# A change to a kernel

A Trainium2 kernel in raw Bass. Each change is traced through the code before it is run; then its result is given, and at the end why.

## The inputs

From the reference program:

~~~python
kernel_name = 'mk_adaln_d2_jaxref_r4_410e2c'
~~~

The reference program's inputs, by name, type and shape:

~~~text
L0_attn_x: float32 [8, 512, 256]
L0_attn_W_qkv: float32 [768, 256]
L0_attn_b_qkv: float32 [768]
L0_attn_W_out: float32 [256, 256]
L0_attn_b_out: float32 [256]
L0_ffn_cn_w1: float32 [256, 256]
L0_ffn_cn_b1: float32 [256]
L0_ffn_cn_w2: float32 [256, 128]
L0_ffn_cn_b2: float32 [128]
L0_ffn_cn_w3: float32 [128, 64]
L0_ffn_cn_b3: float32 [64]
L0_ffn_cn_w4: float32 [64, 1]
L0_ffn_cn_b4: float32 [1]
L0_ffn_gc_w1: float32 [256, 128]
L0_ffn_gc_b1: float32 [128]
L0_ffn_gc_w2: float32 [128, 64]
L0_ffn_gc_b2: float32 [64]
L0_ffn_gc_w3: float32 [64, 1]
L0_ffn_gc_b3: float32 [1]
L0_ffn_adaptive_range: float32 [1]
L0_c: float32 [8, 256]
L0_wmod: float32 [256, 1536]
L1_attn_W_qkv: float32 [3072, 256]
L1_attn_W_out: float32 [256, 512]
L1_ffn_gate_w: float32 [8, 256]
L1_ffn_w1: float32 [8, 256, 1024]
L1_ffn_w2: float32 [8, 1024, 256]
L1_c: float32 [8, 256]
L1_wmod: float32 [256, 1536]
~~~

## The kernel

This version passes the check below. Parts that the changes do not touch are left out, as marked.

~~~python
from itertools import chain, islice
import concourse.bass as bass
from concourse import mybir
F32 = mybir.dt.float32
BF16 = mybir.dt.bfloat16
I32 = mybir.dt.int32
U32 = mybir.dt.uint32
ALU = mybir.AluOpType
ACT = mybir.ActivationFunctionType
AX = mybir.AxisListType
P = 128
B, T, D = 8, 512, 256
NT = T // P
KC = D // P
EPS = 1e-5
H0, HD0, LB = 16, 16, 64
NBLK = T // LB
NR = P // 32
H1, HD1 = 8, 64
NHP = H1 // 2
CH1 = H1 * HD1
UNIT_TILES = ((0, 1), (2,), (3,))
NV = len(UNIT_TILES)
NU = NHP * NV
TILE_AT = (0, P, 0, 0)
WIDTH = (3 * P, 3 * P, 4 * P)
E, F = 8, 1024
FC = F // P
CAP = 2 * T // E
NQ = B // 2
FIRST = 4
BIG = 1e30
CYCLES = 3
SA, CA, GA, SB, CB, GB = (KC * i for i in range(6))
NMOD = 6 * KC
ROWS = [[GA], [GA, GB]]
GROUPS = [(0, 6), (6, 2)]
GROUP_ROWS = [slice(0, 6 * E), slice(64, 64 + 2 * E)]
HEAD = """
    0silu:0 0x0:0 0cols:0 0stats:0 0mod_load:0 0norm:0 0spare:0 0wqkv_load:0 0turn_c:0 1stats:0 1x0:0 0feat:0 0cols:1
    0setup:0 1norm:0 0mod_load:1 0rows:0 0kq:0 0kq:1 0turn_c:1 0clear:0 1feat:0 0spare:1 0sc0:0 0sc0:1 0wt0:0 0wt0:1
    1kq:0 1kq:1 1bias0:0 1silu:0 0v:0 1v:1 1mod_load:0 0tp0:1 0tp0:0 0setup0:0 0sc0:2 0bias0:0 1sc0:0 1mod_load:1 0v:1
    1v:0 0wt0:2 0tp0:2 0tp0:3 0sc0:3 1cols:0 0pv0:0 0tp0:5 1wt0:0 0tp0:4 0wt0:3 0pv0:1 1sc0:1 1turn_c:0 0spare:2 0pv0:2
    0tp0:7 0tp0:6 1tp0:0 1tp0:1 1wt0:1 1sc0:2 0pv0:3 0ga0_load:0 1sc0:3 1wt0:2 1tp0:2 1tp0:3 1wt0:3 0spare:3 1pv0:0
    0out0:0 1cols:1 1pv0:1 0out0:1 1tp0:4 0w0_load:0 1tp0:5 1tp0:7 0stats:1 1tp0:6 1pv0:2 0spare:4 1pv0:3 0feat:1
    0norm:1 1out0:0 0cn1:0 0gc:0 1out0:1 0sums:0 0cn2:0 0twist:0 1ga0_load:0 0gc:1 0cn3:0 1stats:1 1norm:1 0gc:2
    0w1_load:0 0cn4:0 0spare:5 1feat:1 0cn1:1 0spare:6 0spare:7 0cn2:1 0cn3:1 0cn4:1 1gc:0 1rows:0 0cn1:2 0spare:8
    1turn_c:1 1cn1:0 0cn2:2 0tables:0 0cn3:2 0spare:9 0cn4:2 0gate0:0 1twist:0 1cn2:0 0fin0:0 0spare:10 1gc:1 0stats:2
    1cn3:0 1gc:2 0norm:2 1cn4:0 0spare:11 0mix_t:0 0feat:2 0join:0.0 0join:1.0 2stats:0 0spare:12 1cn1:1 0proj:0.2
    1cn2:1 0vc:2 1cn3:1 0join:0.1 2bias0:0 0turn_vu:0 2norm:0 0join:0.2 2feat:0 0join:0.3 1cn4:1 1cn1:2 2kq:0 2kq:1
    1cn2:2 0look:0.0 0term:0 0look:0.1 2sc0:0 0look:0.2 2sc0:1 2v:0 2v:1 1cn3:2 2wt0:0 2wt0:1 0vc:1 0join:1.1 2tp0:0
    2tp0:1 2sc0:2 0join:1.2 1cn4:2 2pv0:0 0join:1.3 2tp0:3 2tp0:2 0proj:1.2 2wt0:2 2sc0:3 0w:0.0 0w:0.1 2ga0_load:0
    2pv0:1 0su:1 1gate0:0 2tp0:5 0turn_vu:1 2tp0:4 2x0:0 0su:0 2wt0:3 0sw:0 0look:1.0 0sw:1 2pv0:2 0sc:0 0look:1.1
    2tp0:6 2tp0:7 0su:2 1fin0:0 0weigh:0 0w:1.0 2pv0:3 0sc:1 0term:1 0sw:2 0sc:2 0look:1.2 0turn:0 2out0:0 0weigh:1
    2out0:1 0vc:0 0su:3 0vc:3 0join:2.0 0su:4 2stats:1 2norm:1 2feat:1 0attend:0 0sw:3 1stats:2 0sw:4 2cn1:0 2gc:0 0sc:3
    0weigh:2 0turn:1 2cn2:0 2twist:0 2gc:1 0attend:1 2cn3:0 1norm:2 0w:1.1 2gc:2 2cn4:0 0su:5 1feat:2 2cn1:1 0proj:2.2
    0join:2.1 0turn_vu:2 0weigh:3 2cn2:1 0turn:2 0join:2.2 0sw:5 0attend:2 2cn3:1 0join:2.3 0turn:3 0look:2.0 0look:2.1
    0sc:4 0sc:5 0term:2 2cn4:1 0weigh:4 0look:2.2 2cn1:2 0proj:3.3 0o_out:0 0proj:3.1 0proj:3.0 0proj:3.2 2cn2:2 0w:2.0
    0w:2.1 0weigh:5 2cn3:2 0attend:3 0turn:4 2cn4:2 0su:6 0su:7 0sw:6 0sw:7 0attend:4 2gate0:0 0look:3.0 0sc:6 0su:8
    0turn:5 0turn_vu:3 2fin0:0 0weigh:6 0term:3 0look:3.1 0sw:8 0sc:7 0attend:5 0w:3.0 0turn:6 0weigh:7 2stats:2 0su:9
    0w:3.1 0o_out:1 0attend:6 0sw:9 0look:3.2 0sc:8 2norm:2 0weigh:8 0proj:3.4 0turn:7 0su:10 0sw:10 0sc:9 0sc:10
    0attend:7 0turn:8 0su:11 0weigh:9 0sw:11 0o_out:2 0attend:8 2feat:2 0weigh:10 0turn:9 0sc:11 0attend:9 0turn:10
"""
PERIOD = """
# ... lines 65 to 78 left out
LAST = """
# ... lines 80 to 123 left out
def place_of(text):
    return tuple(int(x) for x in text.split(".")) if "." in text else int(text)
def written(table):
    for item in table.split():
        step, place = item.split(":")
        yield step[1:], int(step[0]), place_of(place)
def period(b):
    for item in PERIOD.split():
        step, place = item.lstrip("+-").split(":")
        batch = b + {"+": 2, "-": -1}.get(item[0], 0)
        if batch >= 0:
            yield step, batch, place_of(place)
def choose_steps(group):
    for i in range(CAP // 8):
        yield "top", group, i
    yield "rank", group, 0
    yield "pos", group, 0
def expert_units():
    units = []
    for n in range(E + FIRST):
        e = n % E
        if n < FIRST:
            pairs = range(NQ - 1)
        elif n < E:
            pairs = range(NQ)
        else:
            pairs = [NQ - 1]
        units += [(e, q, n) for q in pairs]
    return units
UNITS = expert_units()
NUNIT = len(UNITS)
LAST_OF = [max(m for m in range(NUNIT) if UNITS[m][2] == n) for n in range(E + FIRST)]
NBUF = 2
ENDS_FROM = 4
NSEVEN = E + FIRST - 1
KEPT = NSEVEN - E
FIRST_LATE = min(m for m in range(NUNIT) if UNITS[m][1] == NQ - 1)
def seven(m):
    return m < NUNIT and UNITS[m][2] < NSEVEN
def ends_in_seven(m):
    return seven(m) and UNITS[m][2] >= ENDS_FROM
def new_ends(m):
    return m < NUNIT and ends_in_seven(m) and UNITS[m][2] != UNITS[m - 1][2]
def buffer_of(m):
    return (m - FIRST_ENDS) % 2 if m >= FIRST_ENDS else 0
def half_of(m, n):
    return 1 - n if seven(m) else n
def new_load(m):
    return seven(m) and UNITS[m][2] != UNITS[m - 1][2]
def kept_at(n):
    return LAST_OF[n] - 1
def brought_at(n):
    return LAST_OF[n - 1]
FIRST_ENDS = min(m for m in range(NUNIT) if ends_in_seven(m))
def slot(n):
    return n % NBUF if n <= E else (NBUF, 1, 0)[n - E - 1]
def laps(n):
    return sum(1 for x in range(n + 1) if slot(x) == slot(n))
def refills(n):
    later = [x for x in range(n + 1, E + FIRST) if slot(x) == slot(n)][:1]
    return later + ([E + 1] if n == E - 2 else [])
# ... lines 185 to 199 left out
    first = "seven" if seven(m) else "hidden"
# ... lines 201 to 237 left out
PRODUCTS = {"feat": KC, "kq": 2, "v": 1, "sc0": 2, "tp0": 1, "pv0": 1, "setup0": 1, "out0": 1, "gc": 1, "twist": KC,
# ... lines 239 to 241 left out
SEVEN = (1, 1, 1, 0)
ENDS = (2, 1, 0, 0)
NJOIN = 3
JOINED = B - 2
JOIN = (1, 1, 1, 0)
def joined(b, hp):
    return b < JOINED and hp < NJOIN
def join_banks(at, b, hp):
    return at["join", b, (hp, 0), 0], at["join", b, (hp, 1), 0], at["join", b, (hp, 2), 0]
def products(step, b, n):
    if step == "cn1":
        return KC if n == 0 else 0
    if step == "seven":
        return SEVEN[n]
    if step == "join":
        return JOIN[n[1]]
    if step == "ends":
        return ENDS[n]
    return PRODUCTS.get(step, 0)
def released(step, b, n, i):
    if step == "join" and n[1] < 2:
        return step, b, (n[0], 3 - n[1])
    if step == "su":
        return "sw", b, n
    if step == "seven" and n < 2:
        return step, b, 3 - n
    if step == "ends" and n == 0:
        return step, b, 2 + i
    return step, b, n
# ... lines 271 to 275 left out
    for step, b, n in order:
# ... lines 277 to 283 left out
def seven_banks(at, m):
    return at["seven", m, 0, 0], at["seven", m, 1, 0], at["seven", m, 2, 0]
def ends_banks(at, m):
    return at["ends", m, 0, 0], at["ends", m, 0, 1], at["ends", m, 1, 0]
def woff(t):
    return (None, 0, 2 * P, 5 * P)[t]
class Arena:
    def __init__(self, nc, at, end):
        self.nc, self.at, self.end = nc, (at + 31) // 32 * 32, end
    def __call__(self, name, shape, dtype=F32):
        size = 2 if dtype == BF16 else 4
        for n in shape[1:]:
            size *= n
        t = self.nc.alloc_sbuf_tensor_at(name, shape, dtype, offset=self.at)
        self.at += (size + 31) // 32 * 32
        assert self.at <= self.end, (name, self.at, self.end)
        return t
class Norm:
    def __init__(self, sb, name):
        self.stats = sb(name + "_stats", [P, NT, 6])
        self.mv = sb(name + "_mv", [P, NT, 2])
        self.rstd = sb(name + "_rstd", [P, NT])
        self.xn = sb(name + "_xn", [P, NT, D])
class Constants:
    def __init__(self, sb):
        self.ident = sb("ident", [P, P])
        self.iota_i = sb("iota_i", [P, P], I32)
        self.iota = sb("iota", [P, P])
        self.tok_i = sb("tok_i", [P, 1], I32)
        self.tile_i = sb("tile_i", [P, NT], I32)
        self.parity = sb("parity", [P, 2])
        self.group = sb("group", [P, P // HD0])
        self.strip = sb("strip", [P, NR])
        self.row = sb("row", [P, 2])
        self.sign = sb("sign", [P, 1])
        self.power = sb("power", [P, NT])
class Modulation:
    def __init__(self, keep, sb, layer, w, rsize):
        n = f"m{layer}"
        self.w, self.rsize = w, rsize
        self.cols = keep(n + "cols", [P, B, NMOD])
        self.cT = sb(n + "cT", [P, KC, B])
        self.th = sb(n + "th", [P, KC, B])
        self.sil = sb(n + "sil", [P, KC, 4, B])
        self.size = sb(n + "size", [P, B, NMOD])
        self.raw = [sb(f"{n}raw{part}", [P, WIDE[part]]) for part in range(2)]
        self.rows = sb(n + "rows", [P, WIDE[1]])
class Block0:
    def __init__(self, sb):
        self.wqkv = sb("wqkv0", [P, KC, 3 * D])
# ... lines 334 to 345 left out
        self.b1 = sb("cb1", [P, KC])
# ... lines 347 to 359 left out
class First:
    def __init__(self, nc, name, x, ga, norm, hT, early, sb):
        self.x, self.ga, self.norm, self.hT = x, ga, norm, hT
# ... lines 363 to 387 left out
        self.sem = {n: nc.alloc_semaphore(n + name) for n in FIRST_SEMAPHORES}
# ... lines 389 to 395 left out
        self.norm = Norm(sb, "n1")
# ... lines 397 to 413 left out
        self.wqkv = sb("wqkv1", [P, KC, 6 * CH1])
# ... lines 415 to 437 left out
    def look(self, j):
        at = (0, P, 0, 3 * P)[j]
        return self.looks[j // 2][:, :, at:at + (j + 1) * P]
def sum_of(b1, hp, i):
    at = 3 * hp + i
    return b1.mixed[at // 4][:, at % 4, :, :]
def pair_of(b1, kk, first, hp):
    return b1.wqkv[:, kk, first * CH1:(first + 2) * CH1].rearrange("p (j c) -> p j c", j=2)[:, :, hp * P:(hp + 1) * P]
class Experts:
# ... lines 447 to 451 left out
        self.part = over("part", [P, 3, P])
        self.w2 = [sb(f"ew2{i}", [P, FC, D]) for i in range(NBUF)]
        self.w1.append(over_s("ew1c", [P, KC, F]))
        self.w2.append(over_s("ew2c", [P, FC, D]))
        self.gb = sb("gbe", [P, B, D])
        self.pick = [sb(f"pick{i}", [P, 2, NT, P], BF16) for i in range(2)]
        self.rows = [sb(f"xrows{i}", [P, D]) for i in range(4)]
        self.xin = [sb(f"xin{i}", [P, KC, 2, P]) for i in range(2)]
        self.xt = sb("xint", [P, 4, P])
        self.h1 = [sb("h1", [P, FC, 2 * P]), over_vc("h1b", [P, FC, 2 * P])]
        self.y = [sb(f"y{i}", [P, D]) for i in range(3)]
        self.gate = sb("gates", [P, NUNIT, 2])
        self.index = sb("indices", [P, NUNIT, 2], U32)
        self.token = sb("token", [P, 2, 2])
SEMAPHORES = [
    "const_pool", "const_dve", "wqkv_in", "w0_in", "w1_in", "setup_dve", "setup_pool", "zeroed",
    "c_in0", "c_in1", "wm_in00", "wm_in01", "wm_in10", "wm_in11", "mod_th", "mod_sil", "mod_col", "mod_row", "rows_out0", "rows_out1",
    "bv_ready",
    "look_half", "look_ready", "term_ready", "w_first", "w_zero", "th", "masked", "exp", "inverse", "weighted", "attended", "o",
    "x1_in", "ga1_in", "x2_mid", "x2_out", "xn_out", "stats_t", "mv_t", "rstd_t", "xn_t", "gate_step", "gate_exp",
    "probs_ready", "rows_in", "top", "left", "rank",
    "summed", "reloaded", "mixed_t", *(f"{n}{hp}" for n in ("join", "join_read", "join_first", "join_fifth", "join_fifth_read") for hp in range(3)), "mixed_w", "kept", *(f"brought{n}" for n in range(KEPT)), "mixed_x", "fifth", "fifth_read", "mixed_ends", "mixed_h", "tail", "tail_copied", "tail_read", "y_done", "chain", "chain_read", "first_read", "sevened", "gb_in", "sel", "picked", "indexed", "fetched0", "fetched1", "fetched2", "fetched3", "added0", "added1",
]
FIRST_SEMAPHORES = [
    "x0_in", "ga0_in", "x1_out", "stats", "mv", "rstd", "xn", "x0_bias", "mx0", "exp0", "all0", "ri0", "weighted0", "x0_mid",
    "gf_base", "cycle", "activated", "combined", "h_next", "h_gated",
]
def state_of(b):
    return 1 if b == 1 else 0
def lap_of(b):
    return b - 1 if b > 1 else 0
def before(b):
    return b - 1 if b > 2 else 0
class Kit:
    def __init__(self, nc, d):
# ... lines 487 to 490 left out
        self.sem = {n: nc.alloc_semaphore(n) for n in SEMAPHORES}
        self.full = [nc.alloc_semaphore(f"full{i}") for i in range(8)]
        self.drained = [nc.alloc_semaphore(f"drained{i}") for i in range(8)]
        self.weights_in = [nc.alloc_semaphore(f"weights_in{i}") for i in range(NBUF + 1)]
        self.banks = [nc.alloc_psum_tensor(f"bank{i}", [P, 512], F32) for i in range(8)]
# ... lines 496 to 501 left out
        self.b1 = Block1(low)
        middle = low.at
        self.b0, b1 = Block0(low), self.b1
        x, ga, norm, hT = low("x0", [P, NT, D]), low("ga0", [P, D]), Norm(low, "n0"), low("hT0", [P, KC, T])
        self.first = [First(nc, "a", x, ga, norm, hT, low, low),
                      First(nc, "b", b1.x, b1.ga, b1.norm, b1.hT[0], Arena(nc, b1.early_at, b1.late_at),
                            Arena(nc, b1.late_at, middle))]
        b1.hT.append(low("hT1b", [P, KC, T]))
        b1.mixed += [low("sums_b", [P, 4, 2, P]), Arena(nc, b1.pos_at, b1.pos_at + 4 * 2 * P)("sums_c", [P, 1, 2, P])]
        b1.hx = low("hx", [P, 4, T // 2])
# ... lines 512 to 519 left out
N_POOL_CONST = 15
COLS = ((0, 2 * KC), (2 * KC, NMOD))
SPARE = (17, 3, 5, 8, 13, 13, 15, 10, 7, 4, 5, 25, 10)
QUARTERS = [slice(32 * q, 32 * q + 32) for q in range(4)]
WIDE = [(hi - lo) * P // 4 for lo, hi in COLS]
HALVES = (slice(0, HD1), slice(HD1, 2 * HD1))
def tensor_engine(k):
    te, s, c_, b0, b1, ex, at = k.nc.tensor, k.sem, k.const, k.b0, k.b1, k.ex, k.at
    full, drained, banks = k.full, k.drained, k.banks
    te.wait_ge(s["const_pool"], 2)
    for step, b, n in k.order:
        f, lap = k.first[state_of(b)], lap_of(b)
        if step == "cols":
            te.wait_ge(s["const_pool"], N_POOL_CONST)
            w, sil = k.mod[b].w, k.mod[b].sil
            i, nth = at[step, b, n, 0]
# ... lines 536 to 555 left out
        elif step == "setup0":
            i, nth = at[step, b, n, 0]
            te.wait_ge(s["w0_in"], 16 * N_W0)
            te.wait_ge(s["bv_ready"], 1)
            te.wait_ge(drained[i], nth - 1)
# ... lines 561 to 574 left out
        elif step == "kq":
            if n == 0:
                if b == 0:
                    te.wait_ge(s["wqkv_in"], 48)
                for c in range(KC):
                    i, nth = at["feat", b, 0, c]
# ... lines 581 to 643 left out
        elif step == "out0":
            if n == 0:
                if b == 0:
                    te.wait_ge(s["setup_dve"], N_SETUP)
                i, nth = at["pv0", b, NBLK // 2 - 1, 0]
                te.wait_ge(drained[i], nth)
# ... lines 650 to 739 left out
                               b1.wqkv[:, kk, 5 * CH1:6 * CH1], start=(kk == 0), stop=(kk == KC - 1))
            mm.then_inc(full[i], 1)
        elif step == "join":
            hp, part = n
            c = b
            (i1, n1), (i2, n2), (i3, n3) = join_banks(at, b, hp)
            hT, hx, half = b1.hT[(b + 1) % 2], b1.hx, T // 2
            def both(bank, left, right, first, last):
                for j in range(2):
                    mm = te.matmul(banks[bank][:, j * half:(j + 1) * half], left[:, j, :], right, start=first and (last or j == 0),
                                   stop=True, skip_group_check=not last)
                return mm
            if part == 0:
                if hp == 0:
                    if b == 0:
                        te.wait_ge(s["w1_in"], 48)
                        te.wait_ge(s["summed"], 1 + 4 * NJOIN)
                    for kk in range(KC):
                        i, nth = at["feat", b, 2, kk]
                        te.wait_ge(drained[i], nth)
                te.wait_ge(drained[i1], n1 - 1)
                both(i1, pair_of(b1, 0, 3, hp), hT[:, 0, 0:half], True, False).then_inc(s[f"join{hp}"], 1)
            elif part == 1:
                te.wait_ge(s["mixed_t"], 4 * (b + 1))
                te.wait_ge(drained[i2], n2 - 1)
                both(i2, sum_of(b1, hp, 0), hx[:, 0, :], True, True).then_inc(s[f"join_fifth{hp}"], 1)
                te.wait_ge(s[f"join_first{hp}"], c + 1)
                both(i1, sum_of(b1, hp, 1), hx[:, 1, :], False, False).then_inc(s[f"join{hp}"], 1)
            elif part == 2:
                te.wait_ge(drained[i3], n3 - 1)
                both(i3, sum_of(b1, hp, 2), hT[:, 1, half:T], True, True).then_inc(full[i3], 1)
# ... lines 771 to 960 left out
        elif step == "index":
# ... lines 962 to 965 left out
            if b == 0:
                te.wait_ge(s["const_dve"], 1)
            for h in range(2):
                if b < NQ - 1 or b == FIRST_LATE:
# ... lines 970 to 999 left out
        elif step == "seven":
# ... lines 1001 to 1003 left out
            def product(bank, left, right):
                for g in range(FC // 2):
                    mm = te.matmul(banks[bank][:, g * P:(g + 1) * P], left[:, g * P:(g + 1) * P], right,
                                   start=True, stop=True)
                return mm
            def chained(left, right, first):
                for g in range(FC // 2):
                    mm = te.matmul(banks[i1][:, g * P:(g + 1) * P], left[:, g * P:(g + 1) * P], right,
                                   start=first and g == 0, stop=True, skip_group_check=True)
                return mm
# ... lines 1014 to 1021 left out
            elif n == 1:
# ... lines 1023 to 1025 left out
                te.wait_ge(drained[i2], n2 - 1)
                product(i2, sums[:, 0, :], xt[:, 0, :]).then_inc(s["fifth"], 1)
                te.wait_ge(s["first_read"], b + 1)
                chained(sums[:, 1, :], xt[:, 1, :], False).then_inc(s["chain"], 1)
            elif n == 2:
                te.wait_ge(drained[i3], n3 - 1)
                product(i3, sums[:, 2, :], xin[:, 1, 1, :]).then_inc(full[i3], 1)
                te.wait_ge(s["chain_read"], 2 * b + 1)
                chained(w1[:, 0, F // 2:F], xt[:, 2, :], False).then_inc(s["chain"], 1)
# ... lines 1035 to 1039 left out
        elif step == "ends":
# ... lines 1041 to 1043 left out
            tops, lows, left, right = range(FC // 2), range(FC // 2, FC), slice(0, P), slice(P, 2 * P)
            def summed(bank, rows, cols, first, last):
                for g in range(FC // 2):
                    mm = te.matmul(banks[bank][:, 0:P], rows(g), cols(g), start=first and g == 0, stop=last or g == FC // 2 - 1,
                                   skip_group_check=True)
                return mm
            if n == 0:
                te.wait_ge(s["mixed_h"], 4 * nth_ends + 1)
                te.wait_ge(s["mixed_ends"], 4 * (load - ENDS_FROM + 1))
                te.wait_ge(drained[iz], nz - 1)
                summed(iz, lambda g: h1s[:, 0, g, :], lambda g: w2[:, g, right], True, False).then_inc(s["tail"], 1)
                te.wait_ge(s["sevened"], 3 * b + 3)
                te.wait_ge(drained[ix], nx - 1)
                summed(ix, lambda g: h1[:, g, left], lambda g: w2[:, g, left], True, False).then_inc(s["tail"], 1)
            elif n == 1:
                j, ready = at["seven", b, 0, 0]
# ... lines 1060 to 1064 left out
                te.wait_ge(s["tail_copied"], 3 * nth_ends + 2)
                summed(ix, lambda g: h1s[:, 1, g, :], lambda g: sums[:, 0, g, :], False, False).then_inc(s["tail"], 1)
            elif n == 2:
                te.wait_ge(s["mixed_h"], 4 * nth_ends + 4)
                summed(iz, lambda g: h1s[:, 3, g, :], lambda g: w2[:, FC // 2 + g, right], False, True
                       ).then_inc(full[iz], 1)
                te.wait_ge(s["tail_copied"], 3 * nth_ends + 3)
                summed(ix, lambda g: h1s[:, 2, g, :], lambda g: sums[:, 1, g, :], False, False).then_inc(s["tail"], 1)
            else:
                te.wait_ge(s["tail_read"], nth_ends + 1)
# ... lines 1075 to 1096 left out
def scalar_engine(k):
    a, s, b0, b1, ex, at = k.nc.scalar, k.sem, k.b0, k.b1, k.ex, k.at
    full, drained, banks = k.full, k.drained, k.banks
    scales = [1.0, 1.0, 0.5 * HD1 ** -0.5, 1.0, 1.0]
    for step, b, n in k.order:
        f, lap = k.first[state_of(b)], lap_of(b)
        if step == "silu":
            a.wait_ge(s[f"c_in{b}"], 16)
            a.activation(k.mod[b].th[:, :, :], k.mod[b].cT[:, :, :], ACT.Tanh, scale=0.5).then_inc(s["mod_th"], 1)
        elif step == "wqkv_load":
            d, done = k.d, s["wqkv_in"]
            a.dma_start(b0.wqkv[:, :, :], d["w_qkv0"].rearrange("(k p) n -> p k n", p=P)).then_inc(done, 16)
            bq = d["L0_attn_b_qkv"].rearrange("(a k p) -> a p k", p=P, k=KC)
            with k.nc.allow_non_contiguous_dma(reason="bias columns"):
                a.dma_start(b0.bq[:, :], bq[0]).then_inc(done, 16)
                a.dma_start(b0.bk[:, :], bq[1]).then_inc(done, 16)
        elif step == "clear":
            whole = k.first[1].v[:, :, :, :].rearrange("p n r e -> p (n r e)")
            a.wait_ge(s["const_pool"], N_POOL_CONST)
            for col in range(0, NBLK * NR * 64, 8 * P):
                a.activation(whole[:, col:col + 8 * P].rearrange("p (i j) -> p i j", j=P),
                             k.const.ident[:, :].unsqueeze(1).to_broadcast([P, 8, P]), ACT.Identity, scale=0.0
                             ).then_inc(s["zeroed"], 1)
        elif step == "cols":
            i, nth = at[step, b, n, 0]
            a.wait_ge(full[i], nth)
            a.copy(k.mod[b].raw[n][:, :], banks[i][:, 0:WIDE[n]]).then_inc(drained[i], 1)
        elif step == "setup":
            a.wait_ge(s["wqkv_in"], 48)
            a.wait_ge(s["setup_pool"], 1)
        elif step == "setup0":
            a.wait_ge(s["w0_in"], 16 * N_W0)
            a.wait_ge(s["setup_dve"], N_SETUP)
        elif step == "feat":
            shift, scale = ((SA, CA), (SB, CB), (SA, CA))[n]
# ... lines 1132 to 1152 left out
        elif step == "kq":
            i, nth = at[step, b, n, 0]
            if b < 2:
                a.wait_ge(s["setup_dve"], 2 + 2 * KC)
            a.wait_ge(full[i], nth)
            for r in range(2):
# ... lines 1159 to 1161 left out
        elif step == "v":
            i, nth = at[step, b, n, 0]
            a.wait_ge(full[i], nth)
            if b == 1:
                a.wait_ge(s["zeroed"], 2)
            for c in range(KC):
                rows = slice(64 * c, 64 * c + 64)
# ... lines 1169 to 1230 left out
        elif step == "cn4":
            if n > 0:
                a.wait_ge(f.sem["h_next"], KC * (CYCLES * lap + n))
            for h in range(2):
                i, nth = at[step, b, n, h]
                a.wait_ge(full[i], nth)
                a.activation(f.tf[:, h * (T // 2):(h + 1) * (T // 2)], banks[i][:, 0:T // 2], ACT.Tanh,
                             bias=b0.b4[:, :], scale=0.5).then_inc(drained[i], 1)
        elif step == "vc":
            i, nth = at[step, b, n, 0]
# ... lines 1241 to 1273 left out
        elif step == "sw":
            g, w = b * NU + n, WIDTH[n % NV]
            if g == 0:
                a.wait_ge(k.first[1].sem["h_gated"], KC)
            if g >= 2:
                for h in range(2):
# ... lines 1280 to 1298 left out
        elif step == "feat_t":
            cols = k.mod[1].cols
            for c in range(KC):
                i, nth = at[step, b, n, c]
                a.wait_ge(full[i], nth)
                a.activation(b1.hTt[:, c, :], banks[i][:, :], ACT.Identity, bias=cols[:, b, SB + c:SB + c + 1],
                             scale=cols[:, b, CB + c:CB + c + 1]).then_inc(drained[i], 1)
        elif step == "gate":
            i, nth = at[step, b, n, 0]
# ... lines 1308 to 1347 left out
N_SETUP = 8 + 2 * KC
N_COLS = (13, 10)
def vector_engine(k):
    v, s, c_, b0, b1, ex, at = k.nc.vector, k.sem, k.const, k.b0, k.b1, k.ex, k.at
    full, drained, banks = k.full, k.drained, k.banks
    v.wait_ge(s["const_pool"], N_POOL_CONST)
    def statistics(norm, x, stats, mv, nth):
        for t in range(NT):
            v.bn_stats(norm.stats[:, t, :], x[:, t, :]).then_inc(stats, 1)
        v.wait_ge(stats, NT * nth)
        for t in range(NT):
            v.bn_aggr(norm.mv[:, t, :], norm.stats[:, t, :]).then_inc(mv, 1)
    def normalise(norm, x, rstd, xn, nth):
        v.wait_ge(rstd, 2 * nth)
        for t in range(NT):
            v.tensor_scalar(norm.xn[:, t, :], x[:, t, :], norm.mv[:, t, 0:1], norm.rstd[:, t:t + 1], ALU.subtract,
                            ALU.mult).then_inc(xn, 1)
    def mix_x(m):
        i, nth = at["turn_x", m, 0, 0]
        xin, xt, mixed = ex.xin[m % 2], ex.xt, s["mixed_x"]
        v.wait_ge(drained[i], nth)
        v.tensor_tensor(xt[:, 0, :], xin[:, 0, 1, :], xin[:, 0, 0, :], ALU.subtract).then_inc(mixed, 1)
        v.tensor_tensor(xt[:, 2, :], xin[:, 1, 1, :], xin[:, 0, 1, :], ALU.subtract).then_inc(mixed, 1)
        v.wait_ge(mixed, 4 * m + 1)
        v.tensor_tensor(xt[:, 1, :], xin[:, 1, 1, :], xt[:, 0, :], ALU.subtract).then_inc(mixed, 1)
        v.wait_ge(mixed, 4 * m + 3)
        v.tensor_tensor(xt[:, 3, :], xin[:, 1, 0, :], xt[:, 1, :], ALU.subtract).then_inc(mixed, 1)
    def mix_h_first(m):
        h1, h1s = ex.h1[buffer_of(m)], ex.h1s
        tops, lows, right = slice(0, FC // 2), slice(FC // 2, FC), slice(P, 2 * P)
        v.wait_ge(s["sevened"], 3 * m + 2)
        v.tensor_tensor(h1s[:, 0, :, :], h1[:, tops, right], h1[:, lows, right], ALU.add).then_inc(s["mixed_h"], 1)
    def mix_h(m):
        h1, h1s, mixed, nth_ends = ex.h1[buffer_of(m)], ex.h1s, s["mixed_h"], k.nth_ends[m]
        tops, lows, left, right = slice(0, FC // 2), slice(FC // 2, FC), slice(0, P), slice(P, 2 * P)
        v.wait_ge(s["sevened"], 3 * m + 3)
        v.tensor_tensor(h1s[:, 2, :, :], h1[:, tops, left], h1[:, tops, right], ALU.subtract).then_inc(mixed, 1)
        v.wait_ge(mixed, 4 * nth_ends + 1)
        v.tensor_tensor(h1s[:, 1, :, :], h1s[:, 0, :, :], h1[:, tops, left], ALU.subtract).then_inc(mixed, 1)
        i, nth = at["seven", m, 0, 0]
        v.wait_ge(drained[i], nth)
        v.wait_ge(mixed, 4 * nth_ends + 3)
        v.tensor_tensor(h1s[:, 3, :, :], h1[:, lows, left], h1s[:, 1, :, :], ALU.subtract).then_inc(mixed, 1)
    n_setup, n_col, n_row = 0, 0, 0
    for step, b, n in k.order:
# ... lines 1393 to 1419 left out
        elif step == "turn_c":
# ... lines 1421 to 1443 left out
            if b == 0 and n == 1:
                v.wait_ge(done, n_col)
                for j in (SB + 1, CB + 1, GB + 1):
                    v.tensor_scalar(cols[:, :, j], cols[:, :, j], c_.sign[:, :], None, ALU.mult).then_inc(done, 1)
                    n_col += 1
            assert n_col == b * N_COLS[0] + (1, N_COLS[b])[n]
        elif step == "rows":
# ... lines 1451 to 1455 left out
            v.wait_ge(done, n_row + 1)
            v.tensor_scalar(size[:, :], size[:, :], 0.25, None, ALU.max).then_inc(done, 1)
            v.tensor_scalar(rows[:, :], raw[:, :], 0.0, 2.0, ALU.is_ge, ALU.mult).then_inc(done, 1)
            v.wait_ge(done, n_row + 3)
# ... lines 1460 to 1462 left out
        elif step == "setup0":
            done = s["setup_dve"]
            v.wait_ge(s["w0_in"], 16 * N_W0)
            v.tensor_copy(f.a1[:, :, 0:P], b0.bv[:, :].unsqueeze(2).to_broadcast([P, KC, P])).then_inc(s["bv_ready"], 1)
            v.tensor_copy(b0.w4[:, :], b0.w4c[:, 0:1].to_broadcast([P, P]))
# ... lines 1468 to 1470 left out
            for w in (b0.w1, b0.g1):
                v.tensor_scalar(w[:, 1, :], w[:, 1, :], c_.sign[:, :], None, ALU.mult).then_inc(done, 1)
            v.wait_ge(done, 4 + 2 * KC)
            v.tensor_scalar(b0.turned[:, :], b0.w1[:, 1, :], -1.0, None, ALU.mult).then_inc(done, 1)
            v.tensor_scalar(b0.sar[:, 0:1], b0.ar[:, :], 0.3, None, ALU.mult).then_inc(done, 1)
            v.tensor_scalar(b0.sar[:, 1:2], b0.ar[:, :], 0.7, None, ALU.mult).then_inc(done, 1)
            v.memset(b0.sar[:, 2:3], 0.1).then_inc(done, 1)
            i, nth = at[step, b, n, 0]
# ... lines 1479 to 1489 left out
            statistics(f.norm, f.x, f.sem["stats"], f.sem["mv"], 3 * lap + n + 1)
# ... lines 1491 to 1738 left out
        elif step == "rank":
            rows, left = b1.rows[GROUP_ROWS[b], :], b1.left[GROUP_ROWS[b], :]
            v.wait_ge(s["left"], (b + 1) * (CAP // 8))
            v.tensor_scalar(left, left, 0.0, None, ALU.is_lt).then_inc(s["rank"], 1)
            v.wait_ge(s["rank"], 4 * b + 1)
            v.tensor_tensor_scan(rows, left, left, 0.0, ALU.add, ALU.max).then_inc(s["rank"], 1)
            v.wait_ge(s["rank"], 4 * b + 2)
            v.tensor_tensor(rows, rows, left, ALU.mult).then_inc(s["rank"], 1)
            v.wait_ge(s["rank"], 4 * b + 3)
            v.tensor_scalar(rows, rows, -1.0, None, ALU.add).then_inc(s["rank"], 1)
        elif step == "pos":
            first, nb = GROUPS[b]
# ... lines 1751 to 1754 left out
        elif step == "pick":
            e, q, _ = UNITS[b]
            if b == 0:
                i, nth = at["feat", B - 1, 2, KC - 1]
                v.wait_ge(full[i], nth)
                for which, laps in ((0, B - 1), (1, 1)):
                    v.wait_ge(k.first[which].sem["x1_out"], 16 * laps)
            if b in (0, FIRST_LATE):
                i, nth = at["pos", 0 if b == 0 else 1, 0, 0]
# ... lines 1764 to 1824 left out
        elif step == "ends":
# ... lines 1826 to 1829 left out
            if n == 1:
                v.wait_ge(s[f"added{(w - 3) % 2}"], 16 * ((w - 3) // 2 + 1))
                v.wait_ge(full[iy], ny)
                v.wait_ge(s["tail_copied"], 3 * nth_ends + 2)
                v.tensor_tensor(y[:, 0:P], banks[iy][:, 0:P], ex.part[:, 1, :], ALU.add).then_inc(drained[iy], 1)
            elif n == 2:
                first = ex.y[2 * b % 3]
                v.wait_ge(full[iz], nz)
                v.wait_ge(s["tail_copied"], 3 * nth_ends + 3)
                v.tensor_tensor(first[:, P:2 * P], banks[iz][:, 0:P], ex.part[:, 2, :], ALU.add).then_inc(drained[iz], 1)
                v.wait_ge(drained[iy], ny)
                v.wait_ge(drained[iz], nz)
# ... lines 1842 to 1844 left out
                v.wait_ge(s["tail"], 4 * nth_ends + 4)
                v.tensor_tensor(y[:, P:2 * P], banks[ix][:, 0:P], ex.part[:, 0, :], ALU.add).then_inc(s["tail_read"], 1)
            elif n == 3:
                v.wait_ge(full[ix], nx)
# ... lines 1849 to 1864 left out
def pool_engine(k):
    g, s, c_, b0, b1, ex, at = k.nc.gpsimd, k.sem, k.const, k.b0, k.b1, k.ex, k.at
    full, drained = k.full, k.drained
    done = s["const_pool"]
    def select(out, compare, fill, base, step, n, mult, nth):
        g.wait_ge(done, nth)
        g.affine_select(out=out, in_=out, compare_op=compare, fill=fill, base=base, pattern=[[step, n]],
                        channel_multiplier=mult).then_inc(done, 1)
# ... lines 1873 to 1886 left out
    g.wait_ge(s["mod_sil"], 1)
    g.memset(k.first[0].v[:, :, :, :], 0.0).then_inc(s["setup_pool"], 1)
    g.wait_ge(done, N_POOL_CONST)
    def inverse_root(norm, mv, rstd, nth):
        g.wait_ge(mv, NT * nth)
        g.tensor_scalar(norm.rstd[:, :], norm.mv[:, :, 1], EPS, None, ALU.add).then_inc(rstd, 1)
        g.wait_ge(rstd, 2 * nth - 1)
        g.tensor_tensor(norm.rstd[:, :], norm.rstd[:, :], c_.power[:, :], ALU.pow).then_inc(rstd, 1)
    for step, b, n in k.order:
# ... lines 1896 to 1972 left out
        elif step == "mix_w" or step == "seven" and n == 1 and new_load(b + 2) and UNITS[b + 2][2] < E:
# ... lines 1974 to 1979 left out
            if NBUF <= load < NBUF + KEPT:
                g.wait_ge(s["kept"], 32 * (load - NBUF + 1))
            g.tensor_tensor(sums[:, 0, :], w1[:, 0, low], w1[:, 1, low], ALU.add).then_inc(mixed, 1)
            g.tensor_tensor(w1[:, 0, low], w1[:, 0, top], w1[:, 0, low], ALU.subtract).then_inc(mixed, 1)
            g.wait_ge(mixed, 4 * load + 2)
            g.tensor_tensor(sums[:, 1, :], sums[:, 0, :], w1[:, 0, top], ALU.subtract).then_inc(mixed, 1)
            g.wait_ge(mixed, 4 * load + 3)
            g.tensor_tensor(sums[:, 2, :], w1[:, 1, top], sums[:, 1, :], ALU.subtract).then_inc(mixed, 1)
        elif step == "seven" and n == 1 and (new_ends(b + 1) and UNITS[b + 1][2] <= E or new_ends(b) and UNITS[b][2] > E):
            load = UNITS[b + 1][2] if UNITS[b][2] < E else UNITS[b][2]
# ... lines 1990 to 1994 left out
            if nth_load == 0:
                i, nth = at[(*k.last_of_wqkv, 0)]
                g.wait_ge(full[i], nth)
            g.tensor_tensor(sums[:, 1, :, :], w2[:, lower, right], w2[:, upper, right], ALU.subtract).then_inc(mixed, 1)
            g.tensor_tensor(w2[:, upper, right], w2[:, upper, right], w2[:, upper, left], ALU.subtract).then_inc(mixed, 1)
            g.wait_ge(mixed, 4 * nth_load + 2)
            g.tensor_tensor(sums[:, 0, :, :], w2[:, lower, right], w2[:, upper, right], ALU.subtract).then_inc(mixed, 1)
            g.wait_ge(mixed, 4 * nth_load + 3)
            g.tensor_tensor(sums[:, 2, :, :], w2[:, lower, left], sums[:, 0, :, :], ALU.subtract).then_inc(mixed, 1)
        elif step == "ends" and n >= 2:
            q, half = UNITS[b][1], n - 2
            w = 2 * b + half
            g.wait_ge(s["y_done"], 2 * k.nth_ends[b] + half + 1)
            g.wait_ge(s["x2_out"], 16 * (2 * q + half + 1))
            g.wait_ge(s[f"added{half}"], 16 * b)
            g.indirect_dma_start(out=k.d["out"], out_offset=bass.IndirectOffsetOnAxis(ap=ex.index[:, b, half:half + 1], axis=0),
                                 in_=ex.y[w % 3][:, :], in_offset=None, element_offset=(2 * q + half) * T * D, compute_op=ALU.add
                                 ).then_inc(s[f"added{half}"], 16)
        elif step == "sums":
            done = s["summed"]
            g.wait_ge(s["w1_in"], 48)
            g.tensor_scalar(b1.wqkv[:, :, 4 * CH1:5 * CH1], b1.wqkv[:, :, 4 * CH1:5 * CH1], -HD1 ** -0.5, None, ALU.mult).then_inc(done, 1)
            for hp in range(NJOIN):
                g.tensor_tensor(sum_of(b1, hp, 0), pair_of(b1, 0, 0, hp), pair_of(b1, 1, 0, hp), ALU.add).then_inc(done, 1)
            g.wait_ge(done, 1)
            for hp in range(NJOIN):
                g.tensor_tensor(pair_of(b1, 0, 0, hp), pair_of(b1, 0, 3, hp), pair_of(b1, 0, 0, hp), ALU.subtract).then_inc(done, 1)
            g.wait_ge(done, 1 + NJOIN)
            for hp in range(NJOIN):
                g.tensor_tensor(sum_of(b1, hp, 1), sum_of(b1, hp, 0), pair_of(b1, 0, 3, hp), ALU.subtract).then_inc(done, 1)
            g.wait_ge(done, 1 + 3 * NJOIN)
            for hp in range(NJOIN):
                g.tensor_tensor(sum_of(b1, hp, 2), pair_of(b1, 1, 3, hp), sum_of(b1, hp, 1), ALU.subtract).then_inc(done, 1)
        elif step == "fetch":
            q = UNITS[b][1]
            i, nth = at["index", b, 0, 0]
            g.wait_ge(drained[i], nth)
            g.tensor_copy(ex.index[:, b, :], ex.token[:, b % 2, :]).then_inc(s["indexed"], 1)
            g.wait_ge(s["indexed"], b + 1)
            for h in range(2):
                w = 2 * b + h
                if w < 2 * FIRST_LATE + 2:
                    g.wait_ge(s["xn_out"], 16 * (2 * q + h + 1))
                if w >= 4:
                    i, nth = at["turn_x", (w - 4) // 2, 0, 0]
                    g.wait_ge(full[i], nth)
                g.indirect_dma_start(out=ex.rows[w % 4][:, :], out_offset=None, in_=k.d[f"xn{2 * q + h}"],
                                     in_offset=bass.IndirectOffsetOnAxis(ap=ex.index[:, b, h:h + 1], axis=0)
                                     ).then_inc(s[f"fetched{w % 4}"], 16)
        elif step == "output":
# ... lines 2045 to 2051 left out
            g.indirect_dma_start(out=k.d["out"], out_offset=bass.IndirectOffsetOnAxis(ap=ex.index[:, b, half:half + 1], axis=0),
                                 in_=ex.y[w % 3][:, :], in_offset=None, element_offset=(2 * q + half) * T * D, compute_op=ALU.add).then_inc(s[f"added{n}"], 16)
def sync_engine(k):
    sp, s, d, b0, b1, ex, at = k.nc.sync, k.sem, k.d, k.b0, k.b1, k.ex, k.at
    full, drained = k.full, k.drained
    def rows_of(name, b):
        return d[name][b * T:(b + 1) * T, :].rearrange("(t p) n -> p t n", p=P)
    for step, b, n in k.order:
# ... lines 2060 to 2091 left out
            for r, j in enumerate(ROWS[b]):
                row = 32 * ((j - COLS[1][0]) * P // WIDE[1])
                sp.dma_start(d[f"rows{b}"][:, r * D:(r + 1) * D], k.mod[b].rows[row:row + B, :]).then_inc(s[f"rows_out{b}"], 16)
        elif step == "reload":
            for hp in range(NJOIN):
                i, nth = join_banks(at, JOINED - 1, hp)[0]
                sp.wait_ge(full[i], nth)
            sp.dma_start(b1.wqkv[:, 0, 0:2 * CH1].rearrange("p (j c) -> p j c", j=2)[:, :, 0:NJOIN * P],
                         d["w_qkv1"][0:P, 0:2 * CH1].rearrange("p (j c) -> p j c", j=2)[:, :, 0:NJOIN * P]
                         ).then_inc(s["reloaded"], 16)
        elif step == "w1_load":
            for which in range(2):
                for part in range(2):
                    i, nth = at["cols", which, part, 0]
                    sp.wait_ge(full[i], nth)
            sp.dma_start(b1.wqkv[:, :, :], d["w_qkv1"].rearrange("(k p) n -> p k n", p=P)).then_inc(s["w1_in"], 16)
            sp.dma_start(b1.wout[:, :, :], d["w_out1"].rearrange("(k p) n -> p k n", p=P)).then_inc(s["w1_in"], 16)
            sp.dma_start(b1.wgate[:, :, :], d["w_gate"].rearrange("(k p) n -> p k n", p=P)).then_inc(s["w1_in"], 16)
        elif step == "x0":
            if lap > 0:
                sp.wait_ge(f.sem["x1_out"], 16 * lap)
                sp.wait_ge(f.sem["xn"], 3 * NT * lap)
            sp.dma_start(f.x[:, :, :], rows_of("L0_attn_x", b)).then_inc(f.sem["x0_in"], 16)
        elif step == "ga0_load":
            if lap == 0:
                sp.wait_ge(s["rows_out0"], 16)
            else:
                sp.wait_ge(f.sem["x0_mid"], 2 * lap)
            sp.dma_start(f.ga[:, :], d["rows0"][b].partition_broadcast(P)).then_inc(f.sem["ga0_in"], 16)
        elif step == "fin0":
            for pair in range(NT // 2):
# ... lines 2123 to 2125 left out
        elif step == "x1_load":
            sp.wait_ge(f.sem["x1_out"], 16 * (lap + 1))
            if b == 0:
                sp.wait_ge(k.first[1].sem["x1_out"], 16)
                sp.wait_ge(s["rows_out1"], 32)
            else:
# ... lines 2132 to 2146 left out
        elif step == "gb_load":
            i, nth = at["feat", B - 1, 2, KC - 1]
            sp.wait_ge(full[i], nth)
            for which, laps in ((0, B - 1), (1, 1)):
                sp.wait_ge(k.first[which].sem["x1_out"], 16 * laps)
            for batch in range(B):
                sp.dma_start(ex.gb[:, batch, :], d["rows1"][batch, D:2 * D].partition_broadcast(P)
# ... lines 2154 to 2189 left out
def program(nc, d):
    for name, shape in [("rows0", [B, D]), ("rows1", [B, 2 * D]), ("x1", [B * T, D])] + [(f"xn{b}", [T, D]) for b in range(B)]:
        d[name] = nc.dram_tensor(name + "_scratch", shape, F32, kind="Internal").ap()
    for load in range(KEPT):
        d[f"mixed{load}"] = nc.dram_tensor(f"mixed{load}_scratch", [P, 4, F // 2], F32, kind="Internal").ap()
    d["out"], d["L0_attn_x"] = (d[name].rearrange("b t n -> (b t) n") for name in ("out", "L0_attn_x"))
    k = Kit(nc, d)
    sync_engine(k)
    pool_engine(k)
    scalar_engine(k)
    vector_engine(k)
    tensor_engine(k)
_DIRECT = ["L0_attn_x", "L0_attn_b_qkv", "L0_attn_b_out", "L0_ffn_cn_w1", "L0_ffn_cn_b1", "L0_ffn_cn_w2",
# ... lines 2203 to 2205 left out
_TURNED = {"w_qkv0": "L0_attn_W_qkv", "w_out0": "L0_attn_W_out", "w_qkv1": "L1_attn_W_qkv", "w_out1": "L1_attn_W_out",
           "w_gate": "L1_ffn_gate_w", "cT0": "L0_c", "cT1": "L1_c"}
def _by_quarters(x):
    import numpy as np
    x = x.reshape(KC, 2, 2, 2, HD0, -1)
    return np.ascontiguousarray(x.transpose(1, 2, 3, 0, 4, 5)).reshape((D, -1) if x.shape[-1] > 1 else (D,))
def kernel(**inputs):
# ... lines 2213 to 2220 left out
    d = {n: nc.dram_tensor(n, x.shape, F32, kind="ExternalInput").ap() for n, x in arrays.items()}
    d["out"] = nc.dram_tensor("out", (B, T, D), F32, kind="ExternalOutput").ap()
# ... lines 2223 to 2226 left out
~~~

## The check

Each version is built for the chip and then run in the instruction-level simulator with its race detector on. The run must end, and the outputs must be finite and agree with the reference within bounds. A version can fail by a data race, a semaphore race, a deadlock, NaN or inf, wrong values, a read of memory that it has not written, or a refusal by the build. The simulator fills memory that was never written with NaN and refuses most reads of bytes that still belong to an earlier tile.

## Change 1, to the kernel above

~~~diff
--- before.py
+++ after.py
@@ -43,7 +43,7 @@
     1v:0 0wt0:2 0tp0:2 0tp0:3 0sc0:3 1cols:0 0pv0:0 0tp0:5 1wt0:0 0tp0:4 0wt0:3 0pv0:1 1sc0:1 1turn_c:0 0spare:2 0pv0:2
     0tp0:7 0tp0:6 1tp0:0 1tp0:1 1wt0:1 1sc0:2 0pv0:3 0ga0_load:0 1sc0:3 1wt0:2 1tp0:2 1tp0:3 1wt0:3 0spare:3 1pv0:0
     0out0:0 1cols:1 1pv0:1 0out0:1 1tp0:4 0w0_load:0 1tp0:5 1tp0:7 0stats:1 1tp0:6 1pv0:2 0spare:4 1pv0:3 0feat:1
-    0norm:1 1out0:0 0cn1:0 0gc:0 1out0:1 0sums:0 0cn2:0 0twist:0 1ga0_load:0 0gc:1 0cn3:0 1stats:1 1norm:1 0gc:2
+    0norm:1 1out0:0 0cn1:0 0gc:0 1out0:1 0sums:0 0cn2:0 0twist:0 1ga0_load:0 0gc:1 0cn3:0 1stats:1 0sums:1 1norm:1 0gc:2
     0w1_load:0 0cn4:0 0spare:5 1feat:1 0cn1:1 0spare:6 0spare:7 0cn2:1 0cn3:1 0cn4:1 1gc:0 1rows:0 0cn1:2 0spare:8
     1turn_c:1 1cn1:0 0cn2:2 0tables:0 0cn3:2 0spare:9 0cn4:2 0gate0:0 1twist:0 1cn2:0 0fin0:0 0spare:10 1gc:1 0stats:2
     1cn3:0 1gc:2 0norm:2 1cn4:0 0spare:11 0mix_t:0 0feat:2 0join:0.0 0join:1.0 2stats:0 0spare:12 1cn1:1 0proj:0.2
@@ -464,7 +464,7 @@
         self.index = sb("indices", [P, NUNIT, 2], U32)
         self.token = sb("token", [P, 2, 2])
 SEMAPHORES = [
-    "const_pool", "const_dve", "wqkv_in", "w0_in", "w1_in", "setup_dve", "setup_pool", "zeroed",
+    "const_pool", "const_dve", "wqkv_in", "w0_in", "w1_first", "w1_in", "setup_dve", "setup_pool", "zeroed",
     "c_in0", "c_in1", "wm_in00", "wm_in01", "wm_in10", "wm_in11", "mod_th", "mod_sil", "mod_col", "mod_row", "rows_out0", "rows_out1",
     "bv_ready",
     "look_half", "look_ready", "term_ready", "w_first", "w_zero", "th", "masked", "exp", "inverse", "weighted", "attended", "o",
@@ -752,7 +752,7 @@
             if part == 0:
                 if hp == 0:
                     if b == 0:
-                        te.wait_ge(s["w1_in"], 48)
+                        te.wait_ge(s["w1_in"], 64)
                         te.wait_ge(s["summed"], 1 + 4 * NJOIN)
                     for kk in range(KC):
                         i, nth = at["feat", b, 2, kk]
@@ -2010,15 +2010,17 @@
             g.indirect_dma_start(out=k.d["out"], out_offset=bass.IndirectOffsetOnAxis(ap=ex.index[:, b, half:half + 1], axis=0),
                                  in_=ex.y[w % 3][:, :], in_offset=None, element_offset=(2 * q + half) * T * D, compute_op=ALU.add
                                  ).then_inc(s[f"added{half}"], 16)
-        elif step == "sums":
+        elif step == "sums" and n == 0:
             done = s["summed"]
-            g.wait_ge(s["w1_in"], 48)
+            g.wait_ge(s["w1_first"], 32)
             g.tensor_scalar(b1.wqkv[:, :, 4 * CH1:5 * CH1], b1.wqkv[:, :, 4 * CH1:5 * CH1], -HD1 ** -0.5, None, ALU.mult).then_inc(done, 1)
             for hp in range(NJOIN):
                 g.tensor_tensor(sum_of(b1, hp, 0), pair_of(b1, 0, 0, hp), pair_of(b1, 1, 0, hp), ALU.add).then_inc(done, 1)
             g.wait_ge(done, 1)
             for hp in range(NJOIN):
                 g.tensor_tensor(pair_of(b1, 0, 0, hp), pair_of(b1, 0, 3, hp), pair_of(b1, 0, 0, hp), ALU.subtract).then_inc(done, 1)
+        elif step == "sums" and n == 1:
+            done = s["summed"]
             g.wait_ge(done, 1 + NJOIN)
             for hp in range(NJOIN):
                 g.tensor_tensor(sum_of(b1, hp, 1), sum_of(b1, hp, 0), pair_of(b1, 0, 3, hp), ALU.subtract).then_inc(done, 1)
@@ -2104,7 +2106,13 @@
                 for part in range(2):
                     i, nth = at["cols", which, part, 0]
                     sp.wait_ge(full[i], nth)
-            sp.dma_start(b1.wqkv[:, :, :], d["w_qkv1"].rearrange("(k p) n -> p k n", p=P)).then_inc(s["w1_in"], 16)
+            w = d["w_qkv1"].rearrange("(k p) n -> p k n", p=P)
+            for first in (0, 3):
+                part = slice(first * CH1, (first + 2) * CH1)
+                sp.dma_start(b1.wqkv[:, :, part], w[:, :, part]).then_inc(s["w1_first"], 16)
+            for first in (2, 5):
+                part = slice(first * CH1, (first + 1) * CH1)
+                sp.dma_start(b1.wqkv[:, :, part], w[:, :, part]).then_inc(s["w1_in"], 16)
             sp.dma_start(b1.wout[:, :, :], d["w_out1"].rearrange("(k p) n -> p k n", p=P)).then_inc(s["w1_in"], 16)
             sp.dma_start(b1.wgate[:, :, :], d["w_gate"].rearrange("(k p) n -> p k n", p=P)).then_inc(s["w1_in"], 16)
         elif step == "x0":
~~~

### Trace

1. The diff, hunk by hunk.
 - `HEAD` gains `0sums:1` after `1stats:1` and before `1norm:1`; `0sums:0` stays where it was.
 - `SEMAPHORES` gains `"w1_first"`.
 - Tensor `join`, part 0, hp 0, b 0: the wait on `w1_in` goes from 48 to 64.
 - Pool `sums` is split by `n`. Place 0 waits `w1_first` for 32 and does the scaling, the first sums and the in-place differences in `b1.wqkv`. Place 1 does the second and third sums into `b1.mixed`.
 - Sync `w1_load`: the one DMA of `b1.wqkv` becomes four column DMAs, two on `w1_first` and two on `w1_in`.

2. Order table. `written` splits `0sums:1` into step `sums`, batch 0, place 1. `place_of("1")` gives the integer 1, so `n == 1` matches, and `0sums:0` gives `n == 0`. Could the extra entry claim a PSUM bank? `products` has no `sums` case and falls to `PRODUCTS.get(step, 0)`. The printed start of `PRODUCTS` has no `sums`; its remaining lines are left out, and so is the body of `all_steps`. With zero products the bank rotation is unchanged. The printed branches for `sums` are on the Pool engine alone.

3. Semaphore supply. The printed list before the change has 8 + 12 + 1 + 12 + 11 + 5 = 49 names, then 3 (`summed`, `reloaded`, `mixed_t`), 15 join names, `mixed_w` and `kept`, 3 `brought` (KEPT = 11 - 8 = 3) and 23 more, which is 95. `FIRST_SEMAPHORES` has 20 names for two states, 40. `full` and `drained` add 16 and `weights_in` 3. The total is 154, then 155, against 256 in the Trainium skill's architecture overview.

4. Column coverage of the load. CH1 = 8 * 64 = 512, so `wqkv` has 3072 columns per k. `first` 0 gives columns 0 to 1024 and `first` 3 gives 1536 to 2560, both on `w1_first`. `first` 2 gives 1024 to 1536 and `first` 5 gives 2560 to 3072, on `w1_in`. The four ranges tile 0 to 3072 without overlap. Each side is [128, 2, 1024] or [128, 2, 512] fp32 with a contiguous last dim of 4 KiB or 2 KiB, and partitions lead on both sides. These are plain HWDGE copies, with few descriptors per engine.

5. Counts. `w1_first` receives 16 + 16 = 32, and the sole printed waiter asks 32. Could it pass with one DMA unfinished? The DMA page of the Trainium skill warns that two transfers in flight on one semaphore let an early count be filled by the other transfer. Here 32 is the entire sum of both, so nothing short of both finishing reaches it. `w1_in` receives 2 * 16 from columns, 16 from `wout` and 16 from `wgate`, 64 in all, and tensor asks 64. An old wait of 48 left anywhere would be satisfiable by mixed partial completions. The two printed waits on `w1_in`, in `join` and `sums`, are both changed. Whether a left-out line waits on it cannot be seen.

6. What `sums` place 0 reads. The `tensor_scalar` rewrites columns 2048 to 2560, inside the `first` 3 DMA. `pair_of(b1, kk, 0, hp)` spans 0 to 1024 and `pair_of(b1, 0, 3, hp)` spans 1536 to 2560. For hp 0 the slices are 0:128 and 512:640 of the pair; for hp 2 they are 256:384 and 768:896. All lie in bytes whose arrival `w1_first` 32 establishes. Meanwhile the `w1_in` DMAs may still be writing 1024:1536 and 2560:3072 of each k. Those bytes are disjoint from everything Pool touches, although interleaved in the row.

7. Does the earlier start let Pool write `b1.mixed` too soon? The old wait implied the `cols` waits in `w1_load` plus completion of `wqkv`, `wout` and `wgate`. In the new code all DMAs still follow the same `sp.wait_ge(full[i], nth)` lines, so the ordering against the modulation products carries over. The only order lost is against completion of the last four DMAs, whose targets are `wqkv` columns, `wout` and `wgate`. `mixed` holds `sums_b`, which has its own allocation, `sums_c` at `pos_at`, and a first buffer whose allocation is left out. It would have to share bytes with live weights to conflict, and those weights are read alongside `sum_of` in the joins.

8. Counts of `summed`. Place 0: scaling brings 1, three first sums bring 4, three differences bring 7. Place 1 waits 1 + NJOIN = 4, then three second sums bring 10; it waits 1 + 3 * NJOIN = 10, and three third sums bring 13. Tensor asks 1 + 4 * 3 = 13. The wait at 10 needs all of 1 + 3 + 3 + 3, so the second sums are included. The wait at 4 stands directly before the second sums, which read `sum_of(…, 0)`, as before. No increment is added or dropped.

9. In-place reuse at place 0. `pair_of(b1, 0, 0, hp)` is read by the first sum and overwritten by the difference after a wait of just 1. Each Q7 core takes its own 16 partitions in instruction order, as the GPSIMD page states, which is an argument about the chip and not about the race detector; the kernel above holds the same pair and passes. The difference also needs the scaled third pair, which is count 1. This sequence is unaltered.

10. The variable `done`. Place 1 assigns `done = s["summed"]` again, so a step between the places that rebinds `done` does no harm. The closure `select` also uses `done`, but its printed purpose is the constants before the loop; after `0sums:0` the name already meant `summed`.

11. Could the split deadlock? Pool now runs its part of `1stats:1`, if any, between the halves. That work waits on vector statistics of batch 1's attention result. Tensor first asks for `summed` at `0join:0.0`, well after `1stats:1` and `1norm:1`. Place 1 waits only on Pool's own earlier increments. Place 0 waits on `w1_load`, which Sync reaches after `1ga0_load`; the latter waits `rows_out0`, issued by Sync at `0rows:0`. Requiring fewer DMAs cannot add an edge to a cycle.

12. Later readers of the split columns. Tensor passes `w1_in` 64 and `summed` 13 at `0join:0.0`, before `0proj:0.2` and `0vc:2` (which reads columns 2560:3072) in `HEAD`. Its queue meets those waits first, so `wout` and `wgate` are also in for the later steps. Formerly `summed` at 13 alone implied all of `w1_in`; the join keeps both waits, closing that dependence. `reload` waits on join `full` counts, downstream of the same point.

13. Weighing. The riskiest new access is Pool's rewrite of `wqkv` columns while two column DMAs and two other weight loads may be in flight. It is closed by `g.wait_ge(s["w1_first"], 32)` together with the disjoint column slices. The arithmetic and its sequence are the same as before. What stays open is a possible unprinted `w1_in` wait or an unprinted consumer of `sums`; the printed lines give no fault. The forecast is a pass.

Verdict before the run: it passes the check (chance of passing: 87 in 100).

### Result

The version passed the check.

## Why change 1 passed

A near version failed with a data race:

~~~text
RaceCondition: Single-core race (core 0)
READ(wqkv1_78) without proper synchronization with prior op WRITE(wqkv1_78) that updates w1_in to 16, but this READ only waited on w1_in >= 0. The prior op is SDMA packets on HWDGE queue of SP (qSPDynamicHW) engines 0,1,2,3,4,5,6,7,8,9,10,11,12,13,14,15 (#32 on engine 0).
Prior Instruction I-258 :  SP DMACopy out=[dt.float32@wqkv1_78_set+1024:[[6144, 128], [3072, 2], [1, 2048]]] in=[dt.float32@w_qkv1_set+1024:[[3072, 128], [393216, 2], [1, 2048]]] queue=qSPDynamicHW mode=Copy oob_is_err=True cce_op=AluOpType.bypass single_packet=False ant_dge_precooked=True  update:S[w1_in]+=16
[cut]
~~~

From that version to this one (the hunks that bear on the fault; 2 others are left out):

~~~diff
--- before.py
+++ after.py
@@ -2011,21 +2011,21 @@
                                  in_=ex.y[w % 3][:, :], in_offset=None, element_offset=(2 * q + half) * T * D, compute_op=ALU.add
                                  ).then_inc(s[f"added{half}"], 16)
-        elif step == "sums":
+        elif step == "sums" and n == 0:
             done = s["summed"]
-            g.wait_ge(s["w1_first"], 16)
+            g.wait_ge(s["w1_first"], 32)
+            g.tensor_scalar(b1.wqkv[:, :, 4 * CH1:5 * CH1], b1.wqkv[:, :, 4 * CH1:5 * CH1], -HD1 ** -0.5, None, ALU.mult).then_inc(done, 1)
             for hp in range(NJOIN):
                 g.tensor_tensor(sum_of(b1, hp, 0), pair_of(b1, 0, 0, hp), pair_of(b1, 1, 0, hp), ALU.add).then_inc(done, 1)
+            g.wait_ge(done, 1)
             for hp in range(NJOIN):
                 g.tensor_tensor(pair_of(b1, 0, 0, hp), pair_of(b1, 0, 3, hp), pair_of(b1, 0, 0, hp), ALU.subtract).then_inc(done, 1)
-            g.wait_ge(done, NJOIN)
+        elif step == "sums" and n == 1:
+            done = s["summed"]
+            g.wait_ge(done, 1 + NJOIN)
             for hp in range(NJOIN):
                 g.tensor_tensor(sum_of(b1, hp, 1), sum_of(b1, hp, 0), pair_of(b1, 0, 3, hp), ALU.subtract).then_inc(done, 1)
-            g.wait_ge(done, 3 * NJOIN)
+            g.wait_ge(done, 1 + 3 * NJOIN)
             for hp in range(NJOIN):
                 g.tensor_tensor(sum_of(b1, hp, 2), pair_of(b1, 1, 3, hp), sum_of(b1, hp, 1), ALU.subtract).then_inc(done, 1)
-        elif step == "scale":
-            g.wait_ge(s["w1_in"], 48)
-            g.tensor_scalar(b1.wqkv[:, :, 4 * CH1:5 * CH1], b1.wqkv[:, :, 4 * CH1:5 * CH1], -HD1 ** -0.5, None, ALU.mult
-                            ).then_inc(s["summed"], 1)
         elif step == "fetch":
             q = UNITS[b][1]
@@ -2108,6 +2108,10 @@
                     sp.wait_ge(full[i], nth)
             w = d["w_qkv1"].rearrange("(k p) n -> p k n", p=P)
-            sp.dma_start(b1.wqkv[:, :, 0:2 * CH1], w[:, :, 0:2 * CH1]).then_inc(s["w1_first"], 16)
-            sp.dma_start(b1.wqkv[:, :, 2 * CH1:6 * CH1], w[:, :, 2 * CH1:6 * CH1]).then_inc(s["w1_in"], 16)
+            for first in (0, 3):
+                part = slice(first * CH1, (first + 2) * CH1)
+                sp.dma_start(b1.wqkv[:, :, part], w[:, :, part]).then_inc(s["w1_first"], 16)
+            for first in (2, 5):
+                part = slice(first * CH1, (first + 1) * CH1)
+                sp.dma_start(b1.wqkv[:, :, part], w[:, :, part]).then_inc(s["w1_in"], 16)
             sp.dma_start(b1.wout[:, :, :], d["w_out1"].rearrange("(k p) n -> p k n", p=P)).then_inc(s["w1_in"], 16)
             sp.dma_start(b1.wgate[:, :, :], d["w_gate"].rearrange("(k p) n -> p k n", p=P)).then_inc(s["w1_in"], 16)
~~~

Pool's `sums` reads more than the first column pair. Its differences read `pair_of(b1, 0, 3, hp)`, which lies in columns 1536:2560, and the scaling rewrites 2048:2560. The change replaces `g.wait_ge(s["w1_in"], 48)`, which covered the whole load, with `g.wait_ge(s["w1_first"], 32)`. That suffices because the loop `for first in (0, 3):` puts both 0:1024 and 1536:2560 on `w1_first`. Since 32 is the full sum of those two DMAs, both must have landed. Of the four DMAs still possibly in flight, the two column ones write 1024:1536 and 2560:3072, which Pool does not touch here; the other two write `wout` and `wgate`.

The near version put only `0:2 * CH1` on `w1_first` and waited for 16, while `sums` still read the pair starting at 3. I-258 writes `wqkv1_78` from offset 1024 for 2048 elements, that is columns 1024:3072, on `w1_in`. The reader is reported as having waited only for `w1_in >= 0`. The reader's own line is cut; it is likely the first difference, reading `pair_of(b1, 0, 3, hp)`.

The rule, from the message and the DMA page, is that a read has to be ordered behind the completion of the DMA that wrote its bytes: here by the reader's own wait for the full count of that DMA's semaphore or, as in tensor's `join`, by a wait on an engine that has made it.

On a chip. No chip run of this version is shown, and a pass in the simulator leaves that open.

The trace in hindsight. The forecast was right. Steps 5 and 6 decided it: both bytes and count match `w1_first` at 32. The near version broke on the bytes: its 16 was the full count of its one `w1_first` DMA, which did not cover 1536:2560. The end of step 7 does not hold on the printed lines: the printed `join` parts read weights from `pair_of(b1, 0, 3, hp)` and the sums, and none of the weights that the last four DMAs bring. The recount agrees: 154 then 155 semaphores, `w1_in` 64, `summed` 1, 4, 7, 10, 13. Steps 2, 5 and 7 leaned on left-out lines (the rest of `PRODUCTS`, other `w1_in` waits, the first `mixed` buffer), and step 11 guessed at Pool's part in `1stats:1`. Step 12 gave 2560:3072 to `vc`, though the branch head is not printed. Step 11's closing sentence about fewer DMAs does not cover the moved second half; the pass settles that no deadlock or race arises there in the simulator.

To carry over. When one load is split into column DMAs on two semaphores, list the columns that each early reader touches; it is enough that every DMA covering them is on a semaphore that it waits for, itself or through an engine that has, with the wait at the sum of the increments of all DMAs in flight on that semaphore.
